# A change to a kernel

A Trainium2 kernel in raw Bass. Each change is traced through the code before it is run; then its result is given, and at the end why.

## The inputs

From the reference program:

~~~python
kernel_name = 'mk_macaron_d1_jaxref_r8_19df3a'
~~~

The reference program's inputs, by name, type and shape:

~~~text
L0_attn_x: float32 [2, 1024, 256]
L0_attn_Wq: float32 [256, 256]
L0_attn_Wk: float32 [256, 256]
L0_attn_Wv: float32 [256, 256]
L0_attn_Wo: float32 [256, 256]
L0_attn_Wg1: float32 [256, 16]
L0_attn_Wg2: float32 [16, 256]
L0_attn_norm_weight: float32 [256]
L0_ffn_gate_weight: float32 [32, 256]
L0_ffn_w1: float32 [32, 128, 256]
L0_ffn_w2: float32 [32, 256, 128]
L0_ffn_w3: float32 [32, 128, 256]
L0_ffn_sw1: float32 [256, 256]
L0_ffn_sw2: float32 [256, 256]
L0_ffn_sw3: float32 [256, 256]
~~~

## The kernel

This version passes the check below. Parts that the changes do not touch are left out, as marked.

~~~python
import itertools
import numpy as np
import concourse.bass as bass
from concourse import mybir
from contextlib import ExitStack
F32 = mybir.dt.float32
F16 = mybir.dt.float16
I32 = mybir.dt.int32
ALU = mybir.AluOpType
ACT = mybir.ActivationFunctionType
AX = mybir.AxisListType
P = 128
B, N, H = 2, 1024, 256
T = B * N
NT = T // P
KC = H // P
E, I = 32, 128
NG, TOPG, TOPK = 8, 3, 6
EG = E // NG
SI = 256
# ... lines 21 to 23 left out
ST = (T * TOPK + E * (P - 1)) // P
ST += ST % 2
NQ = ST // 2
NB = T * TOPK // P
NP = NB // 2
RR = 36
SPAN = (RR + 1) * P
LN_EPS, RMS_EPS = 1e-5, 1e-6
WE = KC * 2 * I
# ... lines 33 to 35 left out
EARLY_PAIRS, MAXIMA_AT = 14, 4
# ... lines 37 to 44 left out
PACED = NQ - NT
# ... lines 46 to 49 left out
TB, KS = 512, SI // P
# ... lines 51 to 54 left out
NOW, LATE = (0, 2), (1, 3)
def constant_layout():
    parts = [("ident", P), ("before", P), ("iota", P), ("token", NT), ("number", NT), ("odd", 2), ("mean", 8),
             ("carry", KC), ("fade", KC * P), ("mask", HEADS * P)]
    at, where = 0, {}
# ... lines 60 to 65 left out
def begun(value):
    return not isinstance(value, int) or value > 0
def last_of(value, most):
    return min(value, most) if isinstance(value, int) else value
def hold(eng, sem, value, held):
    eng.wait_ge(sem, value)
    eng.sem_inc(held, 1)
class Chain:
    def __init__(self, eng, sem):
        self.eng, self.sem, self.n, self.k = eng, sem, 0, 0
    def __call__(self, ins):
        self.n, self.k = self.n + 1, self.k + 1
        ins.then_inc(self.sem, 1)
        self.eng.wait_ge(self.sem, self.n)
    def loop(self, turns, steps, body, start=0):
        before = self.n
# ... lines 82 to 86 left out
def program(nc, x_in, w13_in, w2_in, gate_in, sw13_in, sw2_in, wqkv_in, wg1_in, wg2_in, wo_in, nw_in,
            const_in, turn_in, out, table, y_table, columns_table):
    ctx = ExitStack()
    with ctx:
        def sb(name, shape, dt=F32):
            return ctx.enter_context(nc.sbuf_tensor(name, shape, dt))
        def sem(name):
            return ctx.enter_context(nc.semaphore(name))
        bank = [ctx.enter_context(nc.psum_tensor(f"bank{i}", [P, 512], F32)) for i in range(8)]
        x = sb("x", [P, NT * H])
        w13, w2 = sb("w13", [P, E * WE]), sb("w2", [P, E * H])
        const = sb("const", [P, OWN])
        gate = sb("gate", [P, KC * E])
        half, eps_ln = sb("half", [P, 2]), sb("eps_ln", [P, 2])
        held, low = sb("held", [P, NT * H]), sb("low", [P, NG - TOPG])
        def c(name, a=0, b=None):
            o, w = CONST[name]
            return const[:, o + a:o + (w if b is None else b)]
        ident = c("ident")
        s_c, s_big, s_shared = sem("s_c"), sem("s_big"), sem("s_shared")
# ... lines 107 to 114 stand in the diff
            sp.dma_start(const[:, :], const_in[:, 0:OWN]).then_inc(s_c, 16)
            sp.dma_start(gate[:, :], gate_in).then_inc(s_c, 16)
            xr = x_in.rearrange("(t p) h -> p t h", p=P)
            for q in range(4):
                a, b = q * NT // 4, (q + 1) * NT // 4
                sp.dma_start(x[:, a * H:b * H].rearrange("p (t h) -> p t h", h=H), xr[:, a:b, :]).then_inc(s_x[q], 16)
        def load_experts(sp):
            for g in range(NG):
                sp.dma_start(w13[:, g * WG:(g + 1) * WG], w13_in[:, g * WG:(g + 1) * WG]).then_inc(s_big, 16)
            for g in range(NG // 2):
                sp.dma_start(w2[:, g * WG:(g + 1) * WG], w2_in[:, g * WG:(g + 1) * WG]).then_inc(s_big, 16)
        N_BIG = NG + NG // 2
        spared = [part[:, i * H:(i + 1) * H] for part, n in ((w13, GONE * WE // H), (w2, GONE)) for i in range(n)]
        s_early = [sem(f"s_early{n}") for n in range(EARLY)]
# ... lines 129 to 132 left out
        def late_products(area, sw13, n, half):
            for m in range(half * KS, (half + 1) * KS):
                for k in range(KC):
                    last = nc.tensor.matmul(bank[m][:, :], sw13[:, k * 2 * SI + m * P:k * 2 * SI + (m + 1) * P],
                                            area[:, (k * len(LATE) + n) * TB:(k * len(LATE) + n + 1) * TB],
                                            start=(k == 0), stop=(k == KC - 1))
            return last
        def ffn(f):
            with ExitStack() as mem:
                combine, share = (mem.enter_context(nc.sbuf_tensor(f"{n}_{f}", [P, NT * TOPK], dt))
                                  for n, dt in (("combine", I32), ("share", F32)))
                ring, sw13, sw2 = (mem.enter_context(nc.sbuf_tensor(f"{n}_{f}", [P, width], F32)) for n, width in (
                    ("ring", KC * SPAN), ("sw13", KC * 2 * SI), ("sw2", KS * H)))
                if f == 0:
                    at = list(itertools.accumulate([(NB % RR + 1) * P, HEADS * P * B, 4 * H]))
                    area, staged = (ring[:, a:b] for a, b in itertools.pairwise(at))
                    back = [ring[:, b * REST * H:(b + 1) * REST * H] for b in range(RB)]
                    assert at[-1] <= KC * SPAN
                    back_ok = [ctx.enter_context(nc.semaphore(f"a_back{b}")) for b in range(RB)]
                    def gather_rows(j, b):
                        for k in range(REST):
                            col = (j // B + b * CH) * TOPK + k
                            nc.gpsimd.indirect_dma_start(
                                out=back[j % RB][:, k * H:(k + 1) * H], out_offset=None, in_=y_table,
                                in_offset=bass.IndirectOffsetOnAxis(ap=combine[:, col:col + 1], axis=0)
                            ).then_inc(back_ok[j % RB], 16)
                    all_there, shared = moe(f, combine, share, ring, area, sw13, sw2)
                    attention(share, back, back_ok, gather_rows, all_there, shared, area, sw13, sw2, staged, ring)
                else:
                    moe(f, combine, share, ring, None, sw13, sw2)
        def moe(f, combine, share, ring, area, sw13, sw2):
            with ExitStack() as mem:
                def sb(name, shape, dt=F32):
                    return mem.enter_context(nc.sbuf_tensor(f"{name}_{f}", shape, dt))
                def sem(name):
                    return ctx.enter_context(nc.semaphore(f"{name}_{f}"))
                E16, G16, W6 = NT * E, NT * NG, NT * TOPK
                xnT, work = held[:, :] if f else ring[:, 0:KC * T], ring[:, KC * T:2 * KC * T]
                blocks = ring[:, :].rearrange("p (k c) -> p k c", k=KC)
# ... lines 172 to 194 stand in the diff
                    spare = (NB % RR + 1) * P
                    again = [ring[:, SPAN + spare:SPAN + spare + KC * TB], ring[:, 0:KC * TB],
                             *(w13[:, reread + n * KC * TB:reread + (n + 1) * KC * TB] for n in range(2))]
                    at_edge = [part[:, a:a + H] for part, at, n in (
                        (w13, GONE * WE, (DONE - GONE) * WE // H), (w2, GONE * H, DONE - GONE),
                        (ring, spare, (SPAN + EDGE * P - spare) // H),
                        (ring, SPAN + spare + KC * TB, (SPAN - spare - KC * TB) // H)) for a in range(at, at + n * H, H)]
                    at_end = [part[:, a:a + H] for part, at, n in (
                        (w2, DONE * H, E - DONE), (w13, reread + 2 * KC * TB, (E * WE - reread - 2 * KC * TB) // H)) for a in range(at, at + n * H, H)]
# ... lines 204 to 210 stand in the diff
                last_of_column = sb("lastcol", [P, 1], I32)
# ... lines 212 to 218 stand in the diff
                parts, taken = [], 0
                for width in (NT * PADG, NT * PADG, NT * PADE, NT * PADE, *([TOPK * P // 2] * 6)):
                    parts.append(work[:, taken:taken + width])
                    taken += width
                assert taken <= KC * T
                parts += [work[:, k * TOPK * P // 2:(k + 1) * TOPK * P // 2] for k in range(2 * RO - 5)]
                group, group_out, val, val_out = parts[0:4]
                iota6, *hots = [a.bitcast(F16) for a in parts[4:]]
                oh, ohh = hots[0:RO], hots[RO:2 * RO]
                s_st = sem("s_st")
                s_var, s_rstd, s_xn, s_tr, s_xt, s_lg = (
                    sem(n) if f == 0 else None for n in ("s_var", "s_rstd", "s_xn", "s_tr", "s_xt", "s_lg"))
                s_low, s_six, s_d, s_e = sem("s_low"), sem("s_six"), sem("s_d"), sem("s_e")
                s_chosen, s_tot, s_pos, s_oh, s_ohh, s_ohs, s_idx = (
                    sem(n) for n in ("s_chosen", "s_tot", "s_pos", "s_oh", "s_ohh", "s_ohs", "s_idx"))
                s_own, s_which, s_slots, s_known = sem("s_own"), sem("s_which"), sem("s_slots"), sem("s_known")
                s_h, s_si, s_g, s_y, s_yc = (sem(n) for n in ("s_h", "s_si", "s_g", "s_y", "s_yc"))
                columns = TOPK if f else EARLY
                WHOLE = TOPK - 2
                s_back = [sem(f"s_back{k}") for k in range(WHOLE)] if f else s_early
                s_last = [[sem(f"s_last{n}_{q}") for q in range(4)] for n in range(2)] if f else []
                s_there, s_add, s_scaled = sem("s_there"), sem("s_add"), sem("s_scaled") if f else None
                s_out, s_here = (sem("s_out"), None) if f else (None, sem("s_here"))
# ... lines 242 to 244 left out
                its = range(T // TB) if f else NOW
                bX, bH, bG, bY = bank[0:2], bank[2:4], bank[4:6], bank[6:8]
                done, read = f * NQ, f * NP
# ... lines 248 to 251 left out
                def part(u, m):
                    return bH[u % 2][:, :].rearrange("p (a m i) -> p a m i", m=2, i=I)[:, :, m, :]
                def two(ap):
                    return ap.rearrange("p (a i) -> p a i", i=I)
                with nc.Block() as block:
                    @block.sync
                    def _(sp):
# ... lines 259 to 263 left out
                        for q in range(4):
# ... lines 265 to 267 left out
                            elif (q + 1) * NT // 4 <= GONE * WE // H:
                                stretch = w13[:, q * NT // 4 * H:(q + 1) * NT // 4 * H]
# ... lines 270 to 272 left out
                        if f == 1:
                            sp.dma_start(columns_table, xnT[:, :]).then_inc(s_st, 16)
                            sp.wait_ge(s_st, 5 * 16)
                            sp.dma_start(w13[:, 0:GONE * WE], w13_in[:, 0:GONE * WE]).then_inc(s_big, 16)
                            sp.dma_start(w2[:, 0:GONE * H], w2_in[:, 0:GONE * H]).then_inc(s_big, 16)
                        if f == 0:
                            sp.wait_ge(s_xt, NT)
                            sp.dma_start(
                                columns_table[:, 0:KC * len(LATE) * TB].rearrange("p (k i t) -> p k i t", k=KC, t=TB),
                                xnT[:, :].rearrange("p (k i t) -> p k i t", k=KC, t=TB)[:, :, LATE[0]::2, :]).then_inc(s_st, 16)
                            load_experts(sp)
                            sp.wait_ge(s_big, N_BIG * 16)
                        def store(it, u):
                            m = it * RY + u
                            sp.wait_ge(e_y, done + m * 2 + 2)
                            sp.dma_start(y_table.rearrange("(p t) h -> p t h", t=ST)[:, bass.ds(m * 4, 4), :],
                                         y[u].rearrange("p (t h) -> p t h", h=H)).then_inc(s_yst[u], 16)
                            if f == 1:
                                sp.wait_ge(s_yst[u], (it + NQ // 2 // RY + 1) * 16)
# ... lines 292 to 297 left out
                        if f == 0:
                            with sp.Fori(0, FILLS) as it:
                                sp.dma_start(
                                    y_table.rearrange("(p t) h -> p t h", t=ST)[:, bass.ds(it * FILL + ST - FILLS * FILL, FILL), :],
                                    w13[:, 0:FILL * H].rearrange("p (t h) -> p t h", h=H)).then_inc(s_fill, 16)
# ... lines 303 to 308 left out
                        sp.wait_ge(e_h, done + NQ - EDGE)
# ... lines 310 to 319 left out
                        if f == 0:
                            for u in range(RY):
                                sp.wait_ge(s_yst[u], NQ // 2 // RY * 16)
# ... lines 323 to 335 left out
                    def _(pool):
# ... lines 337 to 360 left out
                        for q in range(NP):
                            ahead = min(AHEAD[f], NEAR + q // NEARER)
                            if q >= ahead:
                                pool.wait_ge(e_xp, read + q - ahead + 1)
# ... lines 365 to 375 left out
                        for n in range(columns):
                            k = TOPK - 1 - n
                            for i in range(NT):
# ... lines 379 to 381 left out
                                if f == 0 and g == 0:
                                    pool.wait_ge(e_xp, NP)
                                if f == 1 and KEEP - NT <= g < KEEP and g % 2 == 0:
                                    pool.wait_ge(e_xp, read + NP - RX + (g - KEEP + NT) // 2 + 1)
                                if g == (KEEP if f else NT):
                                    pool.wait_ge(e_h, done + GONE * NT // 2)
                                    pool.wait_ge(e_yp, done + GONE * NT // 2)
                                if f == 1 and g == KEEP + len(spared):
                                    pool.wait_ge(e_h, done + NQ - EDGE)
                                    pool.wait_ge(e_yp, done + NQ - EDGE)
                                if f == 1 and g == ENDED:
                                    pool.wait_ge(e_yp, done + NQ)
                                if f == 0 and g % 2 == 0 and PACED + g // 2 <= NQ:
                                    pool.wait_ge(e_h, PACED + g // 2)
                                pool.indirect_dma_start(
                                    out=returned[g % len(returned)], out_offset=None, in_=y_table,
                                    in_offset=bass.IndirectOffsetOnAxis(
# ... lines 399 to 401 left out
                    def _(act):
# ... lines 403 to 407 left out
                        nc.scalar.copy(before16[:, :], c("before"))
                        nc.scalar.copy(v3(iota6, TOPK), wide(c("iota"), TOPK)).then_inc(s_six, 1)
                        for i in range(NT if f == 0 else 0):
                            act.wait_ge(s_tr, i + 1)
                            nc.scalar.copy(xnT[:, :].rearrange("p (c t) -> p c t", c=KC)[:, :, i * P:(i + 1) * P],
                                           bT[i % 2][:, 0:H].rearrange("p (c t) -> p c t", c=KC)).then_inc(s_xt, 1)
                        def silu(it):
# ... lines 415 to 417 left out
                            for k in range(KS):
                                last = nc.scalar.activation(s1[:, k * TB:(k + 1) * TB], bS[k][:, :], ACT.Silu)
# ... lines 420 to 433 left out
                        def gate(q, u):
                            act.wait_ge(e_h, done + q + 1)
                            if begun(q - 1):
                                act.wait_ge(e_g, done + q - 1)
                            nc.scalar.activation(two(es[u % 2][:, :]), part(u, 0), ACT.Silu).then_inc(e_s, 1)
                        def output(q, u, lap):
                            act.wait_ge(e_yp, done + q + 1)
                            stored = (f * (NQ // RA) + lap) * 16
# ... lines 442 to 472 stand in the diff
                        pairs(NQ - RA, NQ // RA - 1, more=False)
                        for u in range(2):
                            output(NQ - 2 + u, RA - 2 + u, NQ // RA - 1)
                        if f == 1:
                            def scaled(n, a=0, b=PAIRS):
                                k = TOPK - 1 - n
                                if n < WHOLE:
                                    act.wait_ge(s_back[n], NT * 16)
# ... lines 481 to 491 left out
                            act.wait_ge(e_y, done + NQ)
# ... lines 493 to 504 left out
                    def _(dve):
                        def stats(i):
# ... lines 507 to 510 left out
                            nc.vector.bn_aggr(mv[:, 2 * i:2 * i + 2], st[:, 6 * i:6 * i + 6]).then_inc(s_var, 1)
                        def norm(i):
                            if i % 2 == 0:
                                dve.wait_ge(s_rstd, i // 2 + 1)
                            nc.vector.tensor_scalar(xn[:, i * H:(i + 1) * H], x[:, i * H:(i + 1) * H],
                                                    mv[:, 2 * i:2 * i + 1], rs[:, i:i + 1],
# ... lines 517 to 526 left out
                        lg = bL[:, 0:E16]
                        def found(out, val, n, pad, k):
                            for i in range(NT):
                                last = nc.vector.max(top[:, 8 * i:8 * i + 8], val[:, pad * i:pad * i + n])
# ... lines 531 to 533 left out
                            for i in range(NT):
                                last = nc.vector.match_replace(out[:, pad * i:pad * (i + 1)], top[:, 8 * i:8 * i + 8],
                                                               val[:, pad * i:pad * (i + 1)], 3e38)
# ... lines 537 to 572 left out
                        ch(nc.vector.tensor_tensor(pad[:, :], start[:, :], first_row[:, :], ALU.subtract))
                        ch(nc.vector.tensor_tensor(count[:, :], inti[:, 0:E], count[:, :], ALU.subtract))
                        ch(nc.vector.tensor_scalar(few[:, :], end[:, :], first_token[:, :], None, ALU.is_le))
                        ch(nc.vector.tensor_reduce(red[:, 0:1], few[:, :], AX.X, ALU.add))
                        ch(nc.vector.tensor_scalar(red[:, 0:1], red[:, 0:1], float(E - 1), None, ALU.min))
                        ch(nc.vector.tensor_scalar(own[:, 0:P], ident, red[:, 0:1], None, ALU.mult))
# ... lines 579 to 581 left out
                        ch(nc.vector.tensor_tensor(v3(place[:, :], E), v3(bPos[:, 0:E16], E),
# ... lines 583 to 610 left out
                        ch(nc.vector.tensor_reduce(tile_start, few[:, :], AX.X, ALU.add))
                        ch(nc.vector.tensor_tensor(tile_start, first_token[:, :], tile_start, ALU.subtract))
                        ch(nc.vector.tensor_scalar(tile_start, tile_start, float(NB * P - 1), None, ALU.min))
                        for n in range(1, NB // RR + 1):
                            ch(nc.vector.tensor_scalar(lap[:, n - 1:n], tile_start, float(n * RR * P), float(RR * P),
                                                       ALU.is_ge, ALU.mult))
                        for n in range(1, NB // RR + 1):
                            ch(nc.vector.tensor_tensor(tile_start, tile_start, lap[:, n - 1:n], ALU.subtract))
                        nc.vector.tensor_scalar(own[:, P:2 * P], ident, tile_start, None, ALU.mult).then_inc(s_own, 1)
# ... lines 620 to 622 left out
                        nc.vector.tensor_copy(which[:, :], bPos[:, 0:2 * ST]).then_inc(s_known, 1)
                        def own_slots():
                            dve.wait_ge(s_e, 1)
                            ch(nc.vector.scalar_tensor_tensor(v3(equal[:, :], E), v3(place[:, :], E), 0.0,
                                                              pad[:, :].unsqueeze(1).broadcast_to([P, NT, E]), ALU.is_gt, ALU.mult))
                            ch(nc.vector.tensor_tensor(equal[:, :], equal[:, :], place[:, :], ALU.add))
                        def highest():
                            for i in range(NT):
                                last = nc.vector.max(top_slot[:, 8 * i:8 * i + 8], equal[:, E * i:E * (i + 1)])
                            ch(last)
                            nc.vector.tensor_reduce(
                                most[:, 0:TOPK * NT // 4].rearrange("p (k q) -> p k q", q=NT // 4),
                                top_slot[:, :].rearrange("p (q t k) -> p k q t", k=8, q=NT // 4)[:, 0:TOPK],
                                AX.X, ALU.max).then_inc(s_own, 1)
                        def returned_rows():
# ... lines 638 to 645 stand in the diff
                        def add_shared(v):
                            first = its[v // 2] * (TB // P) + v % 2 * 2
                            at = slice(first * H, (first + 2) * H)
                            dve.wait_ge(s_y, v + 1)
                            nc.vector.scalar_tensor_tensor(x[:, at], bYs[v % len(bYs)][:, :], 0.5, x[:, at], ALU.mult, ALU.add
                                                           ).then_inc(s_yc, 1)
                        if f == 0:
                            for v in range(2 * len(its)):
                                add_shared(v)
# ... lines 655 to 661 stand in the diff
                            if isinstance(q, int) and q and q % (RR // 2) == 0:
                                last = nc.vector.tensor_copy(blocks[:, :, RR * P:SPAN], new[:, :, 0])
                            last.then_inc(e_in, 1)
# ... lines 665 to 678 stand in the diff
                        def weight_sums():
                            ch(nc.vector.tensor_reduce(red[:, :], v3(wts[:, :], E), AX.X, ALU.add))
                            ch(nc.vector.scalar_tensor_tensor(red[:, :], red2[:, :], 1e-20, red[:, :], ALU.mult, ALU.add))
                            ch(nc.vector.reciprocal(red[:, :], red[:, :]))
                            ch(nc.vector.tensor_scalar(red[:, :], red[:, :], 0.5, None, ALU.mult))
                        def weights():
                            ch(nc.vector.tensor_tensor(v3(wts[:, :], E), v3(wts[:, :], E), wide(red[:, :], E), ALU.mult))
                        def shares(k):
# ... lines 687 to 689 left out
                            ch(nc.vector.tensor_reduce(v3(share[:, :], TOPK)[:, :, k], v3(equal[:, :], E), AX.X, ALU.add))
                        def add_row(n, i, before, shared):
                            k, g = TOPK - 1 - n, n * NT + i
                            dve.wait_ge(s_back[n], NT * 16)
                            if begun(before):
                                dve.wait_ge(s_add, before)
                            if begun(shared):
# ... lines 697 to 700 left out
                        def pairs(q0, n, at=None, first=False):
                            for i in range(n):
                                q = q0 + i
                                if first and i == 0:
                                    own_slots()
                                if first and i == 1:
                                    highest()
                                if first and i == 2:
                                    returned_rows()
                                if first and i == MAXIMA_AT:
                                    last_tiles()
                                if first and i == 5:
                                    chosen_weights()
                                if first and i == 6:
                                    weight_sums()
                                if first and i == 7:
                                    weights()
                                if first and 8 <= i < 8 + TOPK:
                                    shares(i - 8)
                                if at is not None:
                                    copy_in(q + 2, i, at + i * 2 * P)
                                elif isinstance(q, int) and q + 2 < NP:
                                    copy_in(q + 2, i, (q + 2) % (RR // 2) * 2 * P)
# ... lines 724 to 731 stand in the diff
                        at, laps = EARLY_PAIRS, [n * RR // 2 - 2 for n in range(1, NB // RR + 1)] + [NP - 2]
                        for end_of in laps:
                            with dve.Fori(0, (end_of - at) // 2) as it:
                                pairs(it * 2 + at, 2, at=it * 4 * P + (at + 2) % (RR // 2) * 2 * P)
                            pairs(end_of, 2)
                            at = end_of + 2
# ... lines 738 to 744 stand in the diff
                        else:
                            def add_rows(n, shared, a=0, b=PAIRS):
                                if shared:
                                    dve.wait_ge(s_yc, shared)
                                for p in range(a, b):
                                    dve.wait_ge(s_scaled, n * PAIRS + p + 1)
                                    if n:
                                        dve.wait_ge(s_add, (n - 1) * PAIRS + p + 1)
# ... lines 753 to 778 left out
                    def _(pe):
                        def transpose_tile(i):
# ... lines 781 to 783 left out
                            for k in range(KC):
                                last = nc.tensor.transpose(bT[i % 2][:, k * P:(k + 1) * P],
                                                           xn[:, i * H + k * P:i * H + (k + 1) * P], ident)
# ... lines 787 to 794 left out
                        def shared_in(it):
                            if f == 0:
                                tokens = [xnT[:, k * T + its[it] * TB:k * T + (its[it] + 1) * TB] for k in range(KC)]
                            else:
                                tokens = [again[it][:, k * TB:(k + 1) * TB] for k in range(KC)]
# ... lines 800 to 804 left out
                            for m in range(2 * KS):
# ... lines 806 to 811 left out
                        def results(v):
# ... lines 813 to 815 left out
                            for i in (2 * v % 4, 2 * v % 4 + 1):
                                for k in range(KS):
                                    last = nc.tensor.matmul(bYs[v % len(bYs)][:, i % 2 * H:(i % 2 + 1) * H],
                                                            gTs[v // 2 % 2][:, k * TB + i * P:k * TB + (i + 1) * P],
                                                            sw2[:, k * H:(k + 1) * H],
                                                            start=(k == 0), stop=(k == KS - 1))
                            last.then_inc(s_y, 1)
                        def ranks():
# ... lines 824 to 830 left out
                            nc.tensor.matmul(bPos[:, 0:E16], before16[:, :], msk16[:, :],
                                             start=True, stop=False, skip_group_check=True)
                            for j in range(NT - 1):
                                cols = msk16[:, j * E:(j + 1) * E]
                                last = nc.tensor.matmul(v3(bPos[:, (j + 1) * E:E16], E), ones16[:, :],
# ... lines 836 to 861 left out
                        pe.wait_ge(s_own, 1)
                        nc.tensor.matmul(bPos[:, 0:2 * ST], ones[:, 0:P], own[:, 0:2 * ST], start=True, stop=True).then_inc(s_which, 1)
# ... lines 864 to 868 left out
                        def experts_of(t, n):
                            _, values = nc.values_load_multi_w_load_instructions(
                                which[0:1, bass.ds(t, n)], engines=[mybir.EngineType.PE], min_val=0, max_val=E - 1,
                                skip_runtime_bounds_check_because="at most the last expert")
                            return list(values)
                        def transpose_in(q, u, lap):
                            pe.wait_ge(s_rows[u], (f * (NP // RX) + lap + 1) * 32)
                            if begun(q - 1):
                                pe.wait_ge(e_in, done + q - 1)
                            for a in range(2):
                                for k in range(KC):
# ... lines 880 to 913 stand in the diff
                            known = {} if first else {i - 4: v for i, v in enumerate(experts_of(q0 * 2 - 4, 4))}
                            for i in range(n):
                                q = q0 + i
                                if more and not (isinstance(q, int) and q + 2 >= NP):
# ... lines 918 to 926 stand in the diff
                                    down(q - 2, i, [known[2 * i - 4], known[2 * i - 3]])
                            return known
                        pe.wait_ge(s_known, 1)
                        transpose_in(0, 0, 0)
                        transpose_in(1, 1, 0)
                        pe.wait_ge(s_big, (N_BIG + 2 * f) * 16)
                        pairs(0, 0, first=True)
                        with pe.Fori(0, NP // RX - 2) as it:
                            pairs(it * RX + RX, it + 1)
                        pairs(NP - RX, NP // RX - 1)
# ... lines 937 to 943 stand in the diff
                            pe.wait_ge(s_here, 16)
                            pe.wait_ge(e_in, NP)
                            late_products(area, sw13, 0, 0).then_inc(s_h, 1)
                        if f == 1:
                            shared_in(0)
                            pe.wait_ge(e_y, done + NQ)
                            for it in range(1, T // TB):
                                shared_in(it)
# ... lines 952 to 956 left out
        def attention(share, back, back_ok, gather_rows, all_there, shared, area, sw13, sw2, staged, ring):
            with ExitStack() as mem:
                def sb(name, shape, dt=F32):
                    return mem.enter_context(nc.sbuf_tensor(f"{name}_a", shape, dt))
                def pair(name, width, rows=P):
                    return [sb(f"{name}{b}", [rows, width]) for b in range(B)]
                def sem(name):
                    return ctx.enter_context(nc.semaphore(f"a_{name}"))
                st, mv, shift = pair("st", 6), pair("mv", 2), pair("shift", 1)
                power, root = pair("power", HEADS + 1), pair("root", HEADS + 1)
                free = RB * REST * H
                xn, xt = [[ring[:, free + k * H:free + (k + 1) * H] for k in (n, n + 1)] for n in (0, 2)]
                assert free + 4 * H <= (NB % RR + 1) * P
                wqkv, wg, turn0, qk, swap = (held[:, a:b] for a, b in itertools.pairwise(
                    itertools.accumulate([0, KC * QKV, KC * H, 4 * H, 2 * H, 2 * H])))
                turn, own = [turn0, sw13], sb("own", [P, OWN_W])
# ... lines 973 to 977 left out
                late_s1 = area[:, KC * len(LATE) * TB:KC * (len(LATE) + 1) * TB]
                late_gT = [area[:, KC * (len(LATE) + 1) * TB:KC * (len(LATE) + 2) * TB], staged]
                wo, nw = sb("wo", [P, KC * H]), sb("nw", [P, KC])
                next_st, next_mv, next_rs = pair("next_st", 6), sb("next_mv", [P, 2 * NT]), sb("next_rs", [P, NT])
                wg1, wg2 = sb("wg1", [HEADS, H]), sb("wg2", [HEADS, H])
                turn_ok = [sem(f"turn{b}") for b in range(B)]
                in_ok, low_ok, wo_ok = sem("in"), sem("low"), sem("wo")
                zero_ok, own_ok, scaled_ok, wg_ok = sem("zero"), sem("own"), sem("scaled"), sem("wg")
                sum_ok = sem("sum")
                (add_ok, mv_ok, var_ok, root_ok, shift_ok, xn_ok, xT_ok, xt_ok, qkp_ok, silu_ok, cos_ok, swap_ok, rot_ok,
                 tt_ok, kq_ok, sp_ok, sm_ok, v_ok, vz_ok, g_ok, sg_ok, o_ok, u_ok, sq_ok, ms_ok, eps_ok, spread_ok, wide_ok, y_ok,
                 p_ok, xa_ok, next_mv_ok, next_var_ok, next_root_ok, next_xn_ok, next_xT_ok, next_xt_ok, next_lg_ok) = (
                    sem(n) for n in ("add mv var root shift xn xT xt qkp silu cos swap rot tt kq sp sm v vz  g sg o u sq "
# ... lines 991 to 1026 left out
                with nc.Block() as block:
                    @block.sync
                    def _(sp):
# ... lines 1030 to 1050 left out
                    def _(pool):
# ... lines 1052 to 1078 left out
                        pool.wait_ge(all_there, ST + 4)
# ... lines 1080 to 1091 left out
                    def _(pe):
# ... lines 1093 to 1188 left out
                        def within(j, b):
# ... lines 1190 to 1320 left out
                    def _(act):
# ... lines 1322 to 1327 left out
                        def copy_xt(j, b):
# ... lines 1329 to 1331 left out
                            nc.scalar.copy(xt[b][:, :], bXP[:, 0:H]).then_inc(xt_ok, 1)
# ... lines 1333 to 1346 left out
                        def gate_weights():
                            act.wait_ge(wg_ok, 1)
                            nc.scalar.copy(wg[:, :], bO[:, :]).then_inc(wg_ok, 1)
                        def copy_qk(j, b):
# ... lines 1351 to 1357 left out
                            nc.scalar.copy(qT[b][:, :], bTT[:, 0:H]).then_inc(kq_ok, 1)
# ... lines 1359 to 1439 left out
                    def _(dve):
                        def add_rows(k):
                            def stage(j, b):
                                n, _ = tile_of(j)
# ... lines 1444 to 1460 left out
                        def moments(j, b):
                            dve.wait_ge(mv_ok, j * 2 + 1)
                            nc.vector.bn_aggr(mv[b][:, :], st[b][:, :]).then_inc(mv_ok, 1)
# ... lines 1464 to 1552 left out
                        def late_add(v):
                            first = LATE[v // 2] * (TB // P) + v % 2 * 2
# ... lines 1555 to 1642 left out
def constants():
    p = np.arange(P)
    slope = 2.0 ** (-8.0 * (np.arange(HEADS) + 1.0) / HEADS)
    of = np.arange(H) // HD
    spare = np.where(np.arange(HEADS) == 0, SPARE, 0.0)
    values = {
        "ident": np.eye(P), "before": (p[:, None] < p[None, :]), "iota": np.tile(p, (P, 1)),
# ... lines 1650 to 1676 left out
def kernel(**inputs):
# ... lines 1678 to 1684 left out
    w13 = np.stack([placed(a["w1"]), placed(a["w3"])]).reshape(2, NG, EG, I, KC, P).transpose(5, 1, 2, 4, 0, 3)
# ... lines 1686 to 1710 left out
~~~

## The check

Each version is built for the chip and then run in the instruction-level simulator with its race detector on. The run must end, and the outputs must be finite and agree with the reference within bounds. A version can fail by a data race, a semaphore race, a deadlock, NaN or inf, wrong values, a read of memory that it has not written, or a refusal by the build. The simulator fills memory that was never written with NaN and refuses most reads of bytes that still belong to an earlier tile.

## Change 1, to the kernel above

~~~diff
--- before.py
+++ after.py
@@ -107,8 +107,8 @@
         s_held, s_half, s_fill = sem("s_held"), sem("s_half"), sem("s_fill")
         s_again = [sem(f"s_again{n}") for n in range(T // TB)]
         s_rows, s_yst = [sem(f"s_rows{u}") for u in range(RX)], [sem(f"s_yst{u}") for u in range(RY)]
-        e_xp, e_in, e_xt, e_h, e_s, e_g, e_gp, e_gt, e_yp, e_y = (
-            sem(f"e_{n}") for n in ("xp", "in", "xt", "h", "s", "g", "gp", "gt", "yp", "y"))
+        e_xp, e_in, e_wc, e_h, e_s, e_g, e_gp, e_yp, e_y = (
+            sem(f"e_{n}") for n in ("xp", "in", "wc", "h", "s", "g", "gp", "yp", "y"))
         ch, chp = Chain(nc.vector, sem("s_ch")), Chain(nc.gpsimd, sem("s_chp"))
         s_x = [sem(f"s_x{q}") for q in range(4)]
         def load_small(sp):
@@ -172,23 +172,25 @@
                 xn = held[:, 0:NT * H]
                 rows = [held[:, u * 2 * H:(u + 1) * 2 * H] for u in range(RX)]
                 own_rows = [held[:, i * H:(i + 1) * H] for i in range(NT)]
-                xt = [sb(f"xt{u}", [P, 2 * H]) for u in range(2)]
+                wc = [sb(f"wc{u}", [P, WE]) for u in range(2)]
                 mids = sb("mids", [P, 6 * 2 * I])
-                es, eg, egT = ([mids[:, (2 * n + u) * 2 * I:(2 * n + u + 1) * 2 * I] for u in range(2)] for n in range(3))
+                es, eg = ([mids[:, (2 * n + u) * 2 * I:(2 * n + u + 1) * 2 * I] for u in range(2)] for n in range(2))
+                wc += [mids[:, 4 * 2 * I:6 * 2 * I], sb("wc", [P, WE])]
                 at = list(itertools.accumulate([0, P, 2 * P, E, E, E, E, E, 6 * NT, P // 2, P // 2]))
                 ones, own, start, end, few, count, first_row, st, *others = (
                     mids[:, a:b] for a, b in itertools.pairwise(at))
                 before16, ones16 = (a.bitcast(F16) for a in others)
-                later_at = list(itertools.accumulate([0, P, E, NT * 8, W6, W6, W6 // 2, W6 // 2]))
+                later_at = list(itertools.accumulate([0, P, E, W6, W6, W6 // 2, W6 // 2]))
                 if f == 0:
                     s1, gTs = sb("s1", [P, KS * TB]), [sb(f"gT{u}", [P, KS * TB]) for u in range(2)]
                     y = gTs
                     returned = own_rows + spared
-                    later = sb("later", [P, later_at[-1]])
+                    later, top_slot = sb("later", [P, later_at[-1]]), s1[:, 0:NT * 8]
                 else:
                     y = [sb(f"ey{u}", [P, 4 * H]) for u in range(RY)]
                     more = sb("more", [P, (KEEP - NT) * H])
                     later = more[:, 4 * E16:4 * E16 + later_at[-1]]
+                    top_slot = more[:, 4 * E16 + later_at[-1]:4 * E16 + later_at[-1] + NT * 8]
                     products = DONE * WE
                     s1, *gTs = [w13[:, products + n * KS * TB:products + (n + 1) * KS * TB] for n in range(3)]
                     reread = products + 3 * KS * TB
@@ -204,7 +206,7 @@
                     returned = [more[:, i * H:(i + 1) * H] for i in range(KEEP - NT)] + own_rows + spared + at_edge
                     ENDED = len(returned)
                     returned = (returned + at_end)[0:TOPK * NT]
-                most, pad, top_slot, *others = (later[:, a:b] for a, b in itertools.pairwise(later_at))
+                most, pad, *others = (later[:, a:b] for a, b in itertools.pairwise(later_at))
                 inti, intj = (a.bitcast(I32) for a in others[:2])
                 lo16, hi16 = (a.bitcast(F16) for a in others[2:])
                 slots, which = sb("slots", [P, NB], I32), sb("which", [P, 2 * ST], I32)
@@ -212,7 +214,7 @@
                 top = sb("top", [P, NT * 8])
                 place, wts, equal = (more[:, k * E16:(k + 1) * E16] if f else sb(n, [P, E16])
                                      for k, n in enumerate(("place", "wts", "equal")))
-                mv, rs = sb("mv", [P, NT * 2]), sb("rs", [P, NT])
+                mv, rs = (None, None) if f else (sb("mv", [P, NT * 2]), sb("rs", [P, NT]))
                 red, red2 = sb("red", [P, NT]), sb("red2", [P, NT])
                 first_token, lap = sb("first_token", [P, 1]), sb("lap", [P, 2])
                 msk16 = more[:, 3 * E16:3 * E16 + E16 // 2].bitcast(F16) if f else sb("msk16", [P, E16], F16)
@@ -442,31 +444,30 @@
                             if u % 2 == 0 and begun(stored):
                                 act.wait_ge(s_yst[u // 2], stored)
                             nc.scalar.copy(y[u // 2][:, u % 2 * 2 * H:(u % 2 + 1) * 2 * H], bY[u % 2][:, :]).then_inc(e_y, 1)
-                        def columns_of(t, n):
+                        def experts_of(t, n):
                             _, values = nc.values_load_multi_w_load_instructions(
-                                which[0:1, bass.ds(t + ST, n)], engines=[mybir.EngineType.Activation], min_val=0,
-                                max_val=RR * P - 1, skip_runtime_bounds_check_because="within the ring")
+                                which[0:1, bass.ds(t, n)], engines=[mybir.EngineType.Activation], min_val=0,
+                                max_val=E - 1, skip_runtime_bounds_check_because="at most the last expert")
                             return list(values)
-                        def tile_columns(q, u, column):
-                            act.wait_ge(e_in, done + q + 1)
+                        def weights_in(q, u, expert):
                             if begun(q - 1):
                                 act.wait_ge(e_h, done + q - 1)
                             for a in range(2):
-                                last = nc.scalar.copy(xt[u % 2][:, a * H:(a + 1) * H].rearrange("p (k i) -> p k i", k=KC),
-                                                      blocks[:, :, bass.ds(column[a], P)])
-                            last.then_inc(e_xt, 1)
+                                last = nc.scalar.copy(wc[u % 2 * 2 + a][:, :], w13[:, bass.ds(expert[a] * WE, WE)])
+                            last.then_inc(e_wc, 1)
                         def pairs(q0, lap, n=RA, first=False, more=True):
-                            column = columns_of(q0 * 2 + 4, 2 * n if more else 2 * n - 4)
+                            expert = experts_of(q0 * 2 + 4, 2 * n if more else 2 * n - 4)
                             for i in range(n):
                                 gate(q0 + i, i)
                                 if i > 1 or not first:
                                     output(q0 + i - 2, (i - 2) % RA, lap - (i < 2))
                                 if i < n - 2 or more:
-                                    tile_columns(q0 + i + 2, i + 2, column[2 * i:2 * i + 2])
+                                    weights_in(q0 + i + 2, i + 2, expert[2 * i:2 * i + 2])
                         act.wait_ge(s_known, 1)
-                        column = columns_of(0, 4)
+                        act.wait_ge(s_big, (N_BIG + 2 * f) * 16)
+                        expert = experts_of(0, 4)
                         for q in range(2):
-                            tile_columns(q, q, column[2 * q:2 * q + 2])
+                            weights_in(q, q, expert[2 * q:2 * q + 2])
                         pairs(0, 0, first=True)
                         with act.Fori(0, NQ // RA - 2) as it:
                             pairs(it * RA + RA, it + 1)
@@ -638,8 +639,8 @@
                             digits(top_slot[:, :])
                             nc.vector.scalar_tensor_tensor(combine[:, :], lo16[:, :], float(ST), hi16[:, :], ALU.mult, ALU.add)
                         def last_tiles():
-                            dve.wait_ge(e_gp, done + MAXIMA_AT)
-                            ch(nc.vector.tensor_reduce(red[:, 0:1], bG[(MAXIMA_AT - 1) % 2][:, 2 * P:3 * P], AX.X, ALU.max))
+                            dve.wait_ge(e_gp, f + 1)
+                            ch(nc.vector.tensor_reduce(red[:, 0:1], bG[0][:, 0:P], AX.X, ALU.max))
                             ch(nc.vector.tensor_scalar(inti[:, 0:1], red[:, 0:1], -1.0, None, ALU.add))
                             ch(nc.vector.tensor_scalar(inti[:, 0:1], inti[:, 0:1], 7, None, ALU.arith_shift_right))
                             nc.vector.tensor_scalar(last_of_column[:, :], inti[:, 0:1], 1, None, ALU.add).then_inc(s_known, 1)
@@ -655,7 +656,7 @@
                         def copy_in(q, u, at):
                             dve.wait_ge(e_xp, read + q + 1)
                             if begun(q - 1):
-                                dve.wait_ge(e_xt, done + q - 1)
+                                dve.wait_ge(e_h, done + q - 1)
                             new = bX[u % 2][:, :].rearrange("p (a k i) -> p k a i", a=2, k=KC)
                             last = nc.vector.tensor_copy(
                                 blocks[:, :, bass.ds(at, 2 * P)].rearrange("p k (a i) -> p k a i", a=2), new)
@@ -665,14 +666,9 @@
                         def multiply(q, u):
                             dve.wait_ge(e_s, done + q + 1)
                             if begun(q - 1):
-                                dve.wait_ge(e_gp, done + q - 1)
+                                dve.wait_ge(e_yp, done + q - 1)
                             nc.vector.tensor_tensor(two(eg[u % 2][:, :]), two(es[u % 2][:, :]), part(u, 1), ALU.mult
                                                     ).then_inc(e_g, 1)
-                        def copy_mid(q, u):
-                            dve.wait_ge(e_gp, done + q + 1)
-                            if begun(q - 1):
-                                dve.wait_ge(e_yp, done + q - 1)
-                            nc.vector.tensor_copy(egT[u % 2][:, :], bG[u % 2][:, 0:2 * P]).then_inc(e_gt, 1)
                         def chosen_weights():
                             ch(nc.vector.tensor_reduce(red2[:, :], v3(wts[:, :], E), AX.X, ALU.add))
                             ch(nc.vector.tensor_tensor(wts[:, :], wts[:, :], msk16[:, :], ALU.mult))
@@ -724,8 +720,6 @@
                                 elif not isinstance(q, int) or q + 2 < NQ:
                                     hold(dve, e_in, done + q + 2, e_in)
                                 multiply(q, i)
-                                if i or not first:
-                                    copy_mid(q - 1, i + 1)
                         for q in range(2):
                             copy_in(q, q, q * 2 * P)
                         pairs(0, EARLY_PAIRS, first=True)
@@ -738,7 +732,6 @@
                         with dve.Fori(0, (NQ - NP) // 2 - 1) as it:
                             pairs(it * 2 + NP, 2)
                         pairs(NQ - 2, 2)
-                        copy_mid(NQ - 1, NQ - 1)
                         if f == 0:
                             for i in range(NT):
                                 add_row(0, i, 0, 2 * len(its))
@@ -880,34 +873,34 @@
                                     last = nc.tensor.transpose(bX[u % 2][:, a * H + k * P:a * H + (k + 1) * P],
                                                                rows[u][:, a * H + k * P:a * H + (k + 1) * P], ident)
                             last.then_inc(e_xp, 1)
-                        def up(q, u, expert):
-                            pe.wait_ge(e_xt, done + q + 1)
+                        def columns_of(t, n):
+                            _, values = nc.values_load_multi_w_load_instructions(
+                                which[0:1, bass.ds(t + ST, n)], engines=[mybir.EngineType.PE], min_val=0,
+                                max_val=RR * P - 1, skip_runtime_bounds_check_because="within the ring")
+                            return list(values)
+                        def up(q, u, column):
+                            pe.wait_ge(e_in, done + q + 1)
+                            pe.wait_ge(e_wc, done + q + 1)
                             if begun(q - 1):
                                 pe.wait_ge(e_g, done + q - 1)
                             for a in range(2):
-                                for k in range(KC):
-                                    last = nc.tensor.matmul(
-                                        bH[u % 2][:, a * 2 * I:(a + 1) * 2 * I],
-                                        xt[u % 2][:, a * H + k * P:a * H + (k + 1) * P],
-                                        w13[:, bass.ds(expert[a] * WE + k * 2 * I, 2 * I)],
-                                        start=(k == 0), stop=(k == KC - 1))
+                                for m in range(2):
+                                    for k in range(KC):
+                                        last = nc.tensor.matmul(
+                                            bH[u % 2][:, (a * 2 + m) * P:(a * 2 + m + 1) * P],
+                                            wc[u % 2 * 2 + a][:, (k * 2 + m) * I:(k * 2 + m + 1) * I],
+                                            ring[:, bass.ds(column[a] + k * SPAN, P)],
+                                            start=(k == 0), stop=(k == KC - 1))
                             last.then_inc(e_h, 1)
-                        def transpose_mid(q, u):
+                        def transpose_most():
+                            pe.wait_ge(s_own, 2)
+                            nc.tensor.transpose(bG[0][:, 0:P], most[:, :], ident).then_inc(e_gp, 1)
+                        def down(q, u, expert):
                             pe.wait_ge(e_g, done + q + 1)
-                            if begun(q - 1):
-                                pe.wait_ge(e_gt, done + q - 1)
-                            if isinstance(q, int) and q == MAXIMA_AT - 1:
-                                pe.wait_ge(s_own, 2)
-                                nc.tensor.transpose(bG[u % 2][:, 2 * P:3 * P], most[:, :], ident)
-                            for a in range(2):
-                                last = nc.tensor.transpose(bG[u % 2][:, a * P:(a + 1) * P], eg[u % 2][:, a * I:(a + 1) * I], ident)
-                            last.then_inc(e_gp, 1)
-                        def down(q, u, expert):
-                            pe.wait_ge(e_gt, done + q + 1)
                             if begun(q - 1):
                                 pe.wait_ge(e_y, done + q - 1)
                             for a in range(2):
-                                last = nc.tensor.matmul(bY[u % 2][:, a * H:(a + 1) * H], egT[u % 2][:, a * I:(a + 1) * I],
+                                last = nc.tensor.matmul(bY[u % 2][:, a * H:(a + 1) * H], eg[u % 2][:, a * P:(a + 1) * P],
                                                         w2[:, bass.ds(expert[a] * H, H)], start=True, stop=True)
                             last.then_inc(e_yp, 1)
                         def pairs(q0, lap, n=RX, more=True, first=False):
@@ -918,9 +911,11 @@
                                     transpose_in(q + 2, (i + 2) % RX, lap + (i + 2) // RX)
                                 if i % 4 == 0:
                                     known.update((2 * i + a, v) for a, v in enumerate(experts_of(q * 2, 8)))
-                                up(q, i, [known[2 * i], known[2 * i + 1]])
-                                if i or not first:
-                                    transpose_mid(q - 1, i + 1)
+                                if i % 2 == 0:
+                                    column = columns_of(q * 2, 4)
+                                up(q, i, column[i % 2 * 2:i % 2 * 2 + 2])
+                                if first and i == MAXIMA_AT:
+                                    transpose_most()
                                 if first and i == 2 and f == 0:
                                     pe.wait_ge(s_yc, 2 * len(its))
                                 if i > 1 or not first:
@@ -937,7 +932,6 @@
                         with pe.Fori(0, (NQ - NP) // 4) as it:
                             pairs(it * 4 + NP, 0, n=4, more=False)
                         known = experts_of(NQ * 2 - 4, 4)
-                        transpose_mid(NQ - 1, NQ - 1)
                         down(NQ - 2, NQ - 2, known[0:2])
                         down(NQ - 1, NQ - 1, known[2:4])
                         if f == 0:
~~~

### Trace

1. Hunks in order.
 - Semaphores: `e_xt` and `e_gt` go and `e_wc` arrives.
 - Buffers: two `xt` tiles are replaced by four `wc` tiles, one being `mids[:, 4 * 2 * I:6 * 2 * I]`. `egT` goes. `top_slot` moves to `s1[:, 0:NT * 8]` at f=0 and to `more`, right behind `later`, at f=1.
 - `mv` and `rs` exist only at f=0.
 - ACT: `tile_columns` becomes `weights_in`, which copies w13 into wc.
 - DVE: `last_tiles` reads `bG[0][:, 0:P]`. `copy_in` waits on `e_h` and `multiply` on `e_yp`. `copy_mid` goes.
 - PE: `up` takes wc as stationary and ring as moving operand. `transpose_mid` goes, `transpose_most` appears, and `down` reads `eg`.

2. Layout of the new product. w13 is transposed to (P, NG, EG, KC, 2, I), so an expert block holds k·256 + m·128 + i. `wc[...][:, (k * 2 + m) * I:...]` picks [h, i] for one k and m. The product with ring's [h, token] gives [i, token] at `(a * 2 + m) * P`. `part(u, m)` reads "p (a m i)", the same columns. `eg` is therefore [i, token] per a, and `down` needs lhsT = [i, token] and w2 = [i, H]. The layout closes.

3. Bounds. `blocks` splits ring with c = SPAN = 4736. The largest column is 4607, and 4607 + 4736 + 128 = 9471, below the width 9472. Each output is 128 fp32 columns and bH fills exactly one bank with four groups. Could a later `start` spoil an earlier group? It clears bits, not data (the Trainium skill, PSUM), and every group finishes both k before the next opens. Closed.

4. mids overlap. `at` runs 0, 128, 384, 416, 448, 480, 512, 544, 640, 704, 768. wc[2] begins at 1024, so the early ACT write of wc[2] misses `own`, `before16` and `ones16`. es is 0..511 and eg is 512..1023, as before.

5. wc reuse. `weights_in(q+2)` overwrites the slots of pair q and waits `e_h >= done + q + 1`, so `up(q)` has finished. Its reader `up(q)` waits `e_wc >= done + q + 1`. First trips: q=0 writes wc[0], wc[1]; q=1 writes wc[2], wc[3]; q=2 waits for e_h 1. ACT waits `s_big` before the first w13 read, at f=1 for the reloaded part also. Closed.

6. Could a gather into w13 catch an ACT read? Pool waits `e_h >= done + GONE * NT // 2`. That count implies `e_wc` of the same count. Later pairs hold experts at or above GONE, since each expert has at most 16 tiles. The bound is as strong for ACT reads ahead of `e_h`, since it speaks of pair numbers. Closed.

7. Ring reuse. NB=96, ST=128, NP=48, NQ=64. `copy_in(q)` overwrites blocks 2q−36 and 2q−35 and waits `e_h >= q - 1`, so tiles up to 2q−3 are read. A remaining tile 2q−2 lags by at most 32 tiles, block 2q−34. No overlap. The extra block 36 is rewritten at q=36, when tiles up to 69 are done, while block 35's readers end by tile 67. The last trips use `hold`, which increments e_in only after waiting for it.

8. Other reuse. `up(q)` waits `e_g >= q - 1`, so bH is free, and gate(q−2) precedes multiply(q−2). `multiply(q)` waits `e_yp >= q - 1`, so down(q−2) has read eg. `down(q)` waits `e_y >= q - 1` for bY. gate waits `e_g >= q - 1` for es. Each reader of a buffer is covered.

9. Cycle test at q=4. PE up(4) needs e_in 5 (copy_in at DVE trip 2), e_wc 5 (ACT trip 2, after output(0)) and e_g 3 (multiply(2)). output(0) needs e_yp 1, down(0) in PE trip 2. multiply(2) needs the same down(0). Then `transpose_most` needs s_own 2, given by `highest` at DVE trip 1. DVE `last_tiles` at trip 4 waits e_gp 1 and sits before multiply(4), which up(4) does not need. Trip 3 closes likewise: weights_in(3) is ACT trip 1, and down(1) precedes multiply(3). At q=63 up needs e_g 62 and multiply(63) needs down(61), issued after up(63). No cycle.

10. `e_gp` now rises once per call: 1 at f=0 and 2 at f=1, matching `f + 1`. bG[0] is written once and read once. Whether hidden lines wait on e_gp cannot be seen.

11. `columns_of` on PE loads four at each even i, used as [0:2] then [2:4]. The last call ends at t = 124 + 4 = 128, inside the ST half. `which` is covered by `pe.wait_ge(s_known, 1)`, and ACT has its own wait.

12. top_slot in s1, f=0. Is s1 still live at DVE trip 1? `add_shared` for v up to 3 waits `s_y >= 4`, so both shared results are computed from gTs, hence s1 has been read. Late work uses `late_s1` in area, and y is gTs. At f=1 the range ends at 2048 + 448 + 128 = 2624, the end of the old `later`. Closed.

13. mv and rs at f=1: `s_var` and `s_rstd` are None there, so stats and norm cannot run. The attention block carries next_mv and next_rs.

14. Space at f=0, bytes per partition. Outer tensors without const: 131364. ffn: 44800. moe: wc 6144, mids 6144, s1 and gT 12288, later 1792, slots/which/lastcol 1412, top 512, three E16 tiles 6144, mv/rs/red 320, small 12, msk16 1024, together 35792. The sum is 211956 plus at least 1536 for const, about 213.5 KB. The growth is 2048 − 512 = 1536. The Trainium skill (SBUF) gives about 208 KiB (212992) usable after a 16 KiB descriptor scratch. With the default scratch this would be over by some 500 to 700 bytes. OWN and the call that could set the scratch size are in left-out lines, so the limit itself is not printed. The reuse of mids, s1 and the dropped f=1 tiles fit a layout trimmed against the real limit. This remains the one open risk, and it would be a build refusal.

15. Weighing. Layout, bounds, waits and cycles all close. The riskiest new access is PE's direct ring read against `copy_in`, closed by `dve.wait_ge(e_h, done + q - 1)`. The space sum is the only candidate fault and rests on unprinted lines. The forecast is a pass, with a build refusal for space as the main alternative.

Verdict before the run: it passes the check (chance of passing: 64 in 100).

### Result

The version was refused by the build.

~~~text
AssertionError: ran out of SBUF while allocating tensor msk16_0 (dt.float16[128, 512]); need 1024B, have 120B (base=229224, top=229344)
  line 1635, in program: ffn(0)
  line 159, in ffn: all_there, shared = moe(f, combine, share, ring, area, sw13, sw2)
  line 220, in moe: msk16 = more[:, 3 * E16:3 * E16 + E16 // 2].bitcast(F16) if f else sb("msk16", [P, E16], F16)
  line 166, in sb: return mem.enter_context(nc.sbuf_tensor(f"{name}_{f}", shape, dt))
~~~

## Trying a fix

Step 14 left this space risk open. At `msk16_0`, base 229224 and top 229344 leave 120 B for 1024 B; the change's net growth is 1536 B. The repair must free at least 904 B at f=0. The ring's last 256 words stay unused until `copy_in(17)`.

~~~diff
--- before.py
+++ after.py
@@ -218,5 +218,5 @@
                 red, red2 = sb("red", [P, NT]), sb("red2", [P, NT])
                 first_token, lap = sb("first_token", [P, 1]), sb("lap", [P, 2])
-                msk16 = more[:, 3 * E16:3 * E16 + E16 // 2].bitcast(F16) if f else sb("msk16", [P, E16], F16)
+                msk16 = (more[:, 3 * E16:3 * E16 + E16 // 2] if f else ring[:, KC * SPAN - E16 // 2:KC * SPAN]).bitcast(F16)
                 parts, taken = [], 0
                 for width in (NT * PADG, NT * PADG, NT * PADE, NT * PADE, *([TOPK * P // 2] * 6)):
~~~

`msk16` now takes ring words 9216 to 9471, blocks 35 and 36 of k=1. `xnT` and `work` end at 8192, and DVE writes block 35 first at trip 15, after `chosen_weights` and all `shares`. The 120 B remain for any left-out allocation. Risks are a left-out later reader of the mask, an early user of the ring's tail, and the f=1 total, which depends on the unprinted `KEEP`; a pass is likelier. Chance of passing: 77 in 100.

The patched version passed the check.

The pass confirms that moving `msk16` into `ring` at f=0 closes the shortage; the patched version was not run on a chip. The patch cures the fault and keeps the whole change. It gives up the mask's own storage, so the mask must be dead by DVE trip 15. "stay unused until `copy_in(17)`" was partly a guess: it rests on left-out lines too, and the pass supports it only for the checked run.

## Why change 1 failed

The rule that decides is the allocator's own limit: the tensors open at one time must fit below its top, and an alias into an open tensor costs nothing. Before the change, the fourth buffer did not exist and the lines fitted with about 600 bytes left after the mask. The tile `sb("wc", [P, WE])` costs 2048 bytes at both values of `f`, while at f=0 moving `top_slot` into `s1` returns 512.

On a chip. The build refuses this version, so no program exists and nothing reaches a chip.

The trace in hindsight. Step 14 went wrong in its conclusion. Its growth of 1536 bytes was right, and its sum of 211956 left out `const`, of which it counted only a minimum. Its limit of 212992 was close to this build's: the message's top is 229344, close to the 224 KiB per partition that the Trainium skill (SBUF) gives as active, before the 16 KiB descriptor scratch is taken off. Neither the exact total nor the exact limit could be had from the printed lines.

What the lines did show was a growth that the 512 bytes returned at f=0 pay for only in part. The step kept this as an open risk but discounted it because the reuse of `mids` and `s1` "fit a layout trimmed against the real limit". That treated apparent care as evidence of space. The fourth buffer is a fresh tile outside any `if f`, while `mv, rs = (None, None) if f` saves space only at f=1.

Step 15 carried the same error into the forecast. The first run stopped at the build and tested no ordering step; the patched version then passed the check.

To carry over. When a change adds an SBUF tile to a nearly full kernel, sum the growth separately for each branch that allocates. Where the limit and the full total are not printed, let net growth weigh as a real risk of refusal, even if nearby lines look carefully packed.
